# A change to a kernel

A Trainium2 kernel in raw Bass. Each change is traced through the code before it is run; then its result is given, and at the end why.

## The inputs

The reference program's inputs, by name, type and shape:

~~~text
L0_attn_x: float32 [4, 512, 128]
L0_attn_wq: float32 [128, 128]
L0_attn_wk: float32 [128, 128]
L0_attn_wv: float32 [128, 128]
L0_attn_wgq: float32 [128, 64]
L0_attn_wgk: float32 [128, 64]
L0_attn_wgv: float32 [128, 64]
L0_attn_r_out_w: float32 [64, 128]
L0_attn_gate_local_w: float32 [16, 8]
L0_attn_gate_remote_w: float32 [16, 8]
L0_attn_w_out: float32 [128, 128]
L0_ffn_w_gate: float32 [352, 128]
L0_ffn_w_up: float32 [352, 128]
L0_ffn_w_down: float32 [128, 352]
L1_attn_w_q: float32 [128, 1024]
L1_attn_w_k: float32 [128, 1024]
L1_attn_w_v: float32 [128, 1024]
L1_attn_w_u: float32 [1024, 128]
L1_attn_b_u: float32 [128]
L1_ffn_w1_w: float32 [512, 128]
L1_ffn_w1_s: float32 [512]
L1_ffn_w2_w: float32 [512, 128]
L1_ffn_w2_s: float32 [512]
L1_ffn_h1_w: float32 [512, 512]
L1_ffn_h1_s: float32 [512]
L1_ffn_h2_w: float32 [512, 512]
L1_ffn_h2_s: float32 [512]
L1_ffn_w3_w: float32 [128, 512]
L1_ffn_w3_s: float32 [128]
L2_attn_Wqkv: float32 [128, 384]
L2_attn_Wproj: float32 [128, 128]
L2_attn_lambda_q1: float32 [64]
L2_attn_lambda_k1: float32 [64]
L2_attn_lambda_q2: float32 [64]
L2_attn_lambda_k2: float32 [64]
L2_ffn_Wqkv: float32 [6, 128, 3072]
L2_ffn_q_scale: float32 [6, 64]
L2_ffn_k_scale: float32 [6, 64]
L2_ffn_Wo: float32 [6, 1024, 128]
L2_ffn_ln_g: float32 [6, 128]
L2_ffn_ln_b: float32 [6, 128]
L2_ffn_W1: float32 [6, 128, 682]
L2_ffn_b1: float32 [6, 682]
L2_ffn_W2: float32 [6, 341, 128]
L2_ffn_b2: float32 [6, 128]
L3_attn_A: float32 [128, 16, 16]
L3_attn_Bp: float32 [128, 16]
L3_attn_Cp: float32 [128, 16]
L3_attn_Dp: float32 [128]
L3_attn_Wg: float32 [128, 128]
L3_attn_bg: float32 [128]
L3_attn_gamma: float32 [128]
L3_attn_beta: float32 [128]
L3_ffn_wqkv: float32 [2, 128, 1536]
L3_ffn_q_scale: float32 [2, 64]
L3_ffn_k_scale: float32 [2, 64]
L3_ffn_wo: float32 [2, 512, 128]
L3_ffn_ln_g: float32 [2, 128]
L3_ffn_ln_b: float32 [2, 128]
L3_ffn_w1: float32 [2, 128, 682]
L3_ffn_b1: float32 [2, 682]
L3_ffn_w2: float32 [2, 341, 128]
L3_ffn_b2: float32 [2, 128]
~~~

## The kernel

This version passes the check below. Parts that the changes do not touch are left out, as marked.

~~~python
from contextlib import ExitStack
import numpy as np
import concourse.bass as bass
from concourse import mybir
ALU = mybir.AluOpType
ACT = mybir.ActivationFunctionType
F32 = mybir.dt.float32
BF16 = mybir.dt.bfloat16
U32 = mybir.dt.uint32
X = mybir.AxisListType.X
P = 128
BATCH, SEQ, DIM = 4, 512, 128
TILES = BATCH * SEQ // P
TPB = SEQ // P
LN_EPS = 1e-5
# ... lines 16 to 18 left out
        self.sem = stage.sem(name)
        self.per = per
    def at(self, it, k=1):
        return it * self.per + k
# ... lines 23 to 33 left out
        for sem in sems:
            self.nc.sync.sem_clear(sem)
        self.nc.all_engine_barrier()
    def sb(self, name, shape, dt=F32):
        return self.ctx.enter_context(self.nc.sbuf_tensor(f"{self.name}_{name}", shape, dt))
    def bank(self, name, shape=(P, 512), dt=F32):
        return self.ctx.enter_context(self.nc.psum_tensor(f"{self.name}_{name}", list(shape), dt))
    def sem(self, name):
        sem = self.ctx.enter_context(self.nc.semaphore(f"{self.name}_{name}"))
        self.sems.append(sem)
        return sem
    def event(self, name, per=1):
        e = Event(self, name, per)
        self.events.append(e)
        return e
    def restart(self):
        self.clear([e.sem for e in self.events])
def spread(ap, axis, n):
    a = ap.unsqueeze(axis)
    shape = list(a.shape)
    shape[axis] = n
    return a.to_broadcast(shape)
def load_inputs(nc, g, dram):
    with Stage(nc, "load") as st:
        loaded = st.sem("loaded")
# ... lines 59 to 61 left out
            def _(pool):
                pool.memset(g["half"][:, :], -0.5).then_inc(halved, 1)
            @block.sync
            def _(sp):
                sp.dma_start(g["x"][:, :, :], dram["L0_attn_x"].rearrange("b (t p) c -> p (b t) c", p=P)).then_inc(loaded, 16)
                sp.dma_start(g["ident"][:, :], dram["c_ident"]).then_inc(loaded, 16)
                sp.dma_start(g["identb"][:, :], dram["c_identb"]).then_inc(loaded, 16)
                sp.wait_ge(loaded, 3 * 16)
def layer_norm(nc, g, name):
    x, xn, xnT, ident = g["x"], g["xn"], g["xnT"], g["ident"]
    with Stage(nc, name) as st:
        stats = st.sb("stats", [P, TPB, 6])
        mv = st.sb("mv", [P, TPB, 2])
        vare = st.sb("vare", [P, TPB])
        rstd = st.sb("rstd", [P, TPB])
        staged = st.sb("staged", [P, TPB, P])
        turned = st.bank("turned")
        stepped = st.event("stepped", 5)
        rooted = st.event("rooted", 1)
# ... lines 81 to 98 left out
                def _(pool):
                    for t in range(TPB):
                        pool.wait_ge(stepped.sem, stepped.at(t, 3))
                        pool.tensor_tensor(rstd[:, t:t + 1], vare[:, t:t + 1], g["half"][:, 0:1], ALU.pow).then_inc(rooted.sem, 1)
                @block.tensor
                def _(pe):
                    for t in range(TPB):
                        pe.wait_ge(stepped.sem, stepped.at(t, 5))
                        pe.transpose(turned[:, t * P:(t + 1) * P], staged[:, t, :], ident[:, :]).then_inc(turned_up.sem, 1)
                @block.scalar
                def _(act):
                    act.wait_ge(turned_up.sem, TPB)
                    act.activation(xnT[:, bass.ds(b * SEQ, SEQ)], turned[:, :], ACT.Copy)
# ... lines 112 to 119 left out
            def _(act):
                act.activation(u[:, :, :], u[:, :, :], ACT.Silu).then_inc(gated, 1)
            @block.vector
            def _(v):
                v.wait_ge(gated, 1)
                v.tensor_tensor(s[:, :, :], s[:, :, :], u[:, :, :], ALU.mult).then_inc(product, 1)
                v.wait_ge(product, 1)
                v.tensor_tensor(x[:, :, :], x[:, :, :], s[:, :, :], ALU.add)
# ... lines 128 to 132 left out
            def _(sp):
                sp.dma_start(out.rearrange("b (t p) c -> p (b t) c", p=P), g["x"][:, :, :]).then_inc(stored, 16)
                sp.wait_ge(stored, 16)
def transformer(nc, g, dram, name, depth, heads, window, hid, wqkv, qs, ks, wo, ln_g, ln_b, w1, b1, w2, b2):
    HD = 64
    INNER = heads * HD
    NG = heads // 8
# ... lines 140 to 147 left out
    NT = depth * TILES
    ND = 3 if window < HD else 2
    xnT, u, ident, identb = g["xnT"], g["u"], g["ident"], g["identb"]
# ... lines 151 to 154 left out
        part = lambda s, k: (s - k) // NG - 1 if (s - k) % NG == 0 and 0 <= (s - k) // NG - 1 < NT else None
# ... lines 156 to 159 left out
    for now, turn, ahead, tail, ffn, last in slots():
        for kind, n in (("q", ahead), ("k", ahead), ("v", ahead)):
            if n is not None:
                wa_job[kind, n] = len(wa_job)
        for kind, n in (("p0", now), ("p1", now), ("gate", ffn), ("up", ffn), ("q", turn), ("k", turn), ("o", now)):
# ... lines 165 to 181 left out
        nothing = st.sb("nothing", [P, 8 * VD])
        resid = st.sb("resid", [P, BATCH, SEQ + 1])
        resid1 = st.sb("resid1", [P, BATCH, SEQ + 1])
        plain = st.sb("plain", [P, TILES, P])
# ... lines 186 to 202 left out
        stats = st.sb("stats", [P, 6])
        mv = st.sb("mv", [P, 2])
        vare = st.sb("vare", [P, 1])
        rstd = st.sb("rstd", [P, 1])
        ln = st.sb("ln", [P, 2, DIM])
# ... lines 208 to 212 left out
        T = st.bank("T", [P, 2, 512])
        S = st.bank("S", [P, 2, 512])
# ... lines 215 to 241 left out
        y_up = st.event("y_up")
# ... lines 243 to 245 left out
        rooted = st.event("rooted")
# ... lines 247 to 314 left out
                            pool.tensor_tensor(inv[:, n % 2, r, :], ssq[:, n % 2, r, :], g["half"][:, 0:8], ALU.pow).then_inc(inved.sem, 1)
                    if tail is not None:
                        pool.wait_ge(lnd.sem, lnd.at(tail, 3))
                        pool.tensor_tensor(rstd[:, :], vare[:, :], g["half"][:, 0:1], ALU.pow).then_inc(rooted.sem, 1)
# ... lines 319 to 330 left out
                def claim(kind, n):
                    if n:
                        if kind == "v":
                            pe.wait_ge(v_in.sem, v_in.at(n - 1))
                        else:
                            pe.wait_ge(normed.sem, normed.at(n - 1, 1 if kind == "q" else 2))
                    return wa[:, wa_job[kind, n] % 3, :]
# ... lines 338 to 481 left out
                def square(kind, n):
                    r = 0 if kind == "q" else 1
                    act.wait_ge(wa_up.sem, wa_up.at(wa_job[kind, n]))
                    if n:
                        act.wait_ge(summed.sem, summed.at(n - 1, r + 1))
                    act.activation(sq[:, r].rearrange("p h d -> p (h d)"), wa[:, wa_job[kind, n] % 3, :], ACT.Square).then_inc(squared.sem, 1)
# ... lines 488 to 619 left out
            def _(act):
                act.activation(plain[0:64, :, :].rearrange("p t k -> p (t k)").rearrange("p (b s) -> p b s", b=BATCH), resid[0:64, :, 0:SEQ], ACT.Copy).then_inc(plained, 1)
                for k in range(BATCH):
                    act.wait_ge(back_up, k + 1)
                    act.activation(u[:, TPB * k:TPB * k + TPB, :].rearrange("p t c -> p (t c)"), (wa[:, 0], wa[:, 1], T[:, 0], T[:, 1])[k], ACT.Copy)
            @block.vector
            def _(v):
                v.tensor_copy(plain[64:P, :, :].rearrange("p t k -> p (t k)").rearrange("p (b s) -> p b s", b=BATCH), resid[64:P, :, 1:SEQ + 1]).then_inc(plained, 1)
            @block.tensor
            def _(pe):
                pe.wait_ge(plained, 2)
                for k in range(BATCH):
                    bank = (wa[:, 0], wa[:, 1], T[:, 0], T[:, 1])[k]
                    for i in range(TPB):
                        m = pe.transpose(bank[:, i * P:(i + 1) * P], plain[:, TPB * k + i, :], ident[:, :])
                    m.then_inc(back_up, 1)
def attention0(nc, g, d):
    H, HD, LH, WIN, LAT = 16, 8, 8, 32, 64
    G, LG = H // 4, LH // 4
    CHUNK = SEQ // LAT
    BLK = 64
    SPAN = WIN + BLK
# ... lines 642 to 646 left out
    s, ident, xnT = g["s"], g["ident"], g["xnT"]
    with Stage(nc, "a0") as st:
# ... lines 649 to 687 left out
        A = st.bank("A", [P, 2, 512])
        B = st.bank("B", [P, 2, 512])
        EF = st.bank("EF", [P, 2, 512])
        T = st.bank("T", [P, 2, 512])
        banks = [r[:, i, :] for r in (A, B, EF, T) for i in range(2)]
        loaded = st.sem("loaded")
# ... lines 694 to 760 left out
            def _(act):
                act.wait_ge(logit_up, 1)
                act.activation(gates[:, :, :, :].rearrange("p t a h -> p (t a h)"), banks[0], ACT.Sigmoid)
                act.wait_ge(lat_up, 1)
                act.wait_ge(zeroed, 7)
                act.activation(gk[:, :, :].rearrange("p c n -> p (c n)"), banks[1], ACT.Identity, bias=kone[:, 0:1], scale=1.0 / CHUNK)
# ... lines 767 to 776 left out
        for half in range(HALVES):
# ... lines 778 to 1144 left out
def ffn0(nc, g, d):
    HID, BL = 352, 16
    HC = [(c, min(P, HID - c)) for c in range(0, HID, P)]
    u, ident, xn = g["u"], g["ident"], g["xn"]
    MAXN = TPB * HID
    with Stage(nc, "f0") as st:
# ... lines 1151 to 1154 left out
        src = st.sb("src", [P, MAXN])
# ... lines 1156 to 1159 left out
        scale = st.sb("scale", [P, MAXN // BL])
# ... lines 1161 to 1164 left out
        bank = [st.bank(f"bank{i}") for i in range(8)]
        loaded = st.sem("loaded")
        zeroed = st.sem("zeroed")
        STEPS = 14
        def round_fp4(v, stepped, base, signed, sign_at, n):
# ... lines 1170 to 1173 left out
            def step(m):
                nonlocal k
                k += 1
                m.then_inc(stepped.sem, 1)
                v.wait_ge(stepped.sem, k)
# ... lines 1179 to 1192 left out
        stepped = st.event("stepped")
        staged = st.event("staged")
        signed = st.event("signed")
        turned = st.event("turned")
# ... lines 1197 to 1200 left out
            def _(pool):
                pool.memset(wgu[:, :, :, :], 0.0).then_inc(zeroed, 1)
# ... lines 1203 to 1212 left out
            def _(v):
                v.wait_ge(loaded, 5 * 16)
                v.wait_ge(zeroed, 1)
                v.tensor_copy(src[:, 0:NW], wgu[:, :, :, :].rearrange("p a c n -> p (a c n)")).then_inc(staged.sem, 1)
                v.tensor_copy(src[:, NW:NW + HID], wd[:, :]).then_inc(staged.sem, 1)
                v.wait_ge(staged.sem, 2)
                round_fp4(v, stepped, 0, signed, 2, NW + HID)
# ... lines 1220 to 1249 left out
        y_up = st.event("y_up")
# ... lines 1251 to 1309 left out
def attention1(nc, g, d):
    H, HD = 16, 64
    PAIRS = H // 2
# ... lines 1313 to 1317 left out
    s, ident, xnT = g["s"], g["ident"], g["xnT"]
    with Stage(nc, "a1") as st:
# ... lines 1320 to 1335 left out
        R = st.sb("R", [P, 2, SEQ])
        oT = st.sb("oT", [P, 2, SEQ])
        A = st.bank("A", [P, 4, 512])
        T = st.bank("T", [P, 2, 512])
        O = st.bank("O")
        Y = st.bank("Y")
        loaded = st.sem("loaded")
        order, jobs, job_of = [], [], {}
# ... lines 1344 to 1364 left out
        for job in order:
# ... lines 1366 to 1383 left out
        y_up = st.event("y_up")
        y_in = st.event("y_in")
        with nc.Block() as block:
# ... lines 1387 to 1397 left out
            def _(pe):
                def claim(job):
# ... lines 1400 to 1410 left out
                def project(kind, n):
                    bank = claim((kind, n, 0))
                    if kind == "v":
                        half, t = divmod(n % PAIRS, TPB)
# ... lines 1415 to 1463 left out
                def out(n):
# ... lines 1465 to 1468 left out
                    for t in range(TPB):
                        m = pe.matmul(Y[:, t * P:(t + 1) * P], oT[:, n % 2, t * P:(t + 1) * P], wu[:, c, :], start=(c == 0 and t == 0), stop=(c == PAIRS - 1),
                                      skip_group_check=True)
# ... lines 1472 to 1488 left out
            def _(act):
                def exps(n, t):
# ... lines 1491 to 1494 left out
                    for h in range(2):
                        act.activation(p[:, n % 2, h, AT[t]:AT[t] + (t + 1) * P], A[:, 2 * (t % 2) + h, 0:(t + 1) * P], ACT.Exp,
                                       bias=nmax[:, n % 2, t, h:h + 1], accum_out=den[:, n % 2, t, h:h + 1]).then_inc(exped.sem, 1)
                def turned(n, i):
# ... lines 1499 to 1505 left out
                for n in range(-4, UNITS + 4):
# ... lines 1507 to 1529 left out
                    if 0 <= n + 4 < UNITS:
                        b, i = divmod(n + 4, PAIRS)
                        half, t = divmod(i, TPB)
# ... lines 1533 to 1538 left out
            def _(pool):
                for n in range(UNITS):
                    pool.wait_ge(recip.sem, n + 1)
                    if n >= 2:
                        pool.wait_ge(T_up.sem, job_of["R", n - 2, 0] + 1)
                    pool.tensor_copy(rep[:, n % 2, :, :, :].rearrange("p t h e -> p (t h) e"),
                                     spread(rden[:, n % 2, :, :].rearrange("p t h -> p (t h)"), 2, HD)).then_inc(spread_in.sem, 1)
            @block.vector
            def _(v):
# ... lines 1548 to 1552 left out
                def turned(n, i):
# ... lines 1554 to 1592 left out
def ffn1(nc, g, d):
    HID, C = 512, 4
    u, xnT = g["u"], g["xnT"]
    with Stage(nc, "f1") as st:
# ... lines 1597 to 1607 left out
        bank = [st.bank(f"bank{i}") for i in range(8)]
        loaded = st.sem("loaded")
# ... lines 1610 to 1617 left out
        y_up = st.event("y_up", TPB)
# ... lines 1619 to 1634 left out
                def _(pool):
                    pool.tensor_copy(xb[:, :], xnT[:, bass.ds(b * SEQ, SEQ)]).then_inc(xb_in.sem, 1)
# ... lines 1637 to 1676 left out
def attention2(nc, g, d):
# ... lines 1678 to 1688 left out
    s, ident, identb, xnT, att = g["s"], g["ident"], g["identb"], g["xnT"], g["u"]
    with Stage(nc, "a2") as st:
# ... lines 1691 to 1714 left out
        A = st.bank("A", [P, 4, 512])
        B = st.bank("B", [P, 4, 512])
        banks = [A[:, i, :] for i in range(4)] + [B[:, i, :] for i in range(4)]
        loaded = st.sem("loaded")
# ... lines 1719 to 1768 left out
            def _(act):
                for n in range(KR):
                    act.wait_ge(v_proj, n + 1)
                    act.activation(vT.rearrange("p (t r) -> p t r", r=KR)[:, :, n], banks[n], ACT.Copy).then_inc(vg_in, 1)
                act.wait_ge(lamd, 2)
                act.activation(lexp[:, :], lsum[:, :], ACT.Exp).then_inc(lamx, 1)
# ... lines 1775 to 1790 left out
        for half in range(HALVES):
# ... lines 1792 to 1796 left out
            with nc.Block() as block:
# ... lines 1798 to 1820 left out
                def _(act):
                    for n in range(0, NF, 2):
                        act.wait_ge(filled.sem, n + 1)
                        dst, src = place(n)
# ... lines 1825 to 1828 left out
                        else:
                            act.activation(dst, src, ACT.Identity, bias=kone[:, 0:1]).then_inc(even_in.sem, 1)
                @block.vector
                def _(v):
                    for n in range(1, NF, 2):
                        v.wait_ge(filled.sem, n + 1)
                        dst, src = place(n)
# ... lines 1836 to 1839 left out
                        else:
                            v.tensor_scalar(dst, src, kone[:, 0:1], None, ALU.add).then_inc(odd_in.sem, 1)
            jobs, job_of = [], {}
# ... lines 1843 to 1865 left out
            shifted = st.event("shifted" + hn)
# ... lines 1867 to 1872 left out
            with nc.Block() as block:
                @block.tensor
                def _(pe):
                    def claim(kind, u, c):
                        k = job_of[kind, u, c]
                        if k >= 4:
# ... lines 1879 to 1881 left out
                            elif was == "maxima":
                                pe.wait_ge(shifted.sem, shifted.at(m))
# ... lines 1884 to 1902 left out
                    def chunk(u, c):
                        k, j = part_of(c)
                        pe.wait_ge(shifted.sem, shifted.at(u))
# ... lines 1906 to 1946 left out
                def _(act):
                    for u in range(UNITS + 1):
                        for c in range(12):
                            if u < UNITS:
# ... lines 1951 to 1953 left out
                                if c == 0 and u >= 2:
                                    act.wait_ge(B_up.sem, job_of["weigh", u - 2, 0] + 1)
                                at = sum(WIDTH[:k])
                                act.activation(pt[:, u % 2, j, at:at + WIDTH[k]], B[:, b % 4, 0:WIDTH[k]], ACT.Exp).then_inc(exped.sem, 1)
                            if c == 7 and u:
# ... lines 1959 to 1962 left out
                                act.activation(oS[:, (u - 1) % 2, :], B[:, b % 4, :], ACT.Copy).then_inc(o_in.sem, 1)
                @block.gpsimd
                def _(pool):
                    nothing = pool.to_reg(0.0)
                    for u in range(UNITS):
                        for kt, at in ((0, START[0]), (1, START[1]), (3, START[3]), (2, START[2])):
                            pool.wait_ge(exped.sem, exped.at(u, {0: 4, 1: 8, 3: 8, 2: 12}[kt]))
                            tile = pt[:, u % 2, :, at:at + P]
                            pool.affine_select(out=tile, in_=tile, pattern=[[0, GH], [1, P]], compare_op=ALU.is_ge, fill=nothing, base=0, channel_multiplier=-1).then_inc(selected.sem, 1)
                @block.vector
                def _(v):
                    def maxima(u, h):
                        t, pair = tile_of(h)
                        v.wait_ge(scored.sem, scored.at(u, h + 1))
                        v.tensor_reduce(nmax[:, u % 2, t, :].rearrange("p (j e) -> p j e", e=32)[:, 2 * pair:2 * pair + 2, 0],
                                        A[:, 2 * pair:2 * pair + 2, 0:(t + 1) * P], X, ALU.max, negate=True).then_inc(maxed.sem, 1)
                    def shift(u):
                        b = job_of["maxima", u, 0]
                        v.wait_ge(B_up.sem, b + 1)
                        row = Q[:, u].rearrange("p t r -> p (t r)")
                        v.tensor_tensor(row, B[:, b % 4, :], row, ALU.add).then_inc(shifted.sem, 1)
                    def finish(u):
# ... lines 1985 to 1990 left out
                        v.tensor_tensor(on[:, u % 2].rearrange("p j t e -> p t j e"), out[:, :, :, 0:HD], spread(rden[:, u % 2], 3, HD),
                                        ALU.mult).then_inc(normed.sem, 1)
                        v.wait_ge(normed.sem, normed.at(u))
                        for pair in range(2):
                            at = (2 * kv + pair) * HD
                            v.scalar_tensor_tensor(out=att[:, (b0 + bl) * TPB:(b0 + bl + 1) * TPB, at:at + HD], in0=on[:, u % 2, 2 * pair + 1],
                                                   scalar=nlam[:, 0:1], in1=on[:, u % 2, 2 * pair], op0=ALU.mult, op1=ALU.add).then_inc(attended.sem, 1)
                    for u in range(-2, UNITS + 1):
                        for h in range(8):
                            if u + 2 < UNITS:
                                maxima(u + 2, h)
                            if h == 3 and 0 <= u + 1 < UNITS:
                                shift(u + 1)
# ... lines 2004 to 2012 left out
        with nc.Block() as block:
            @block.tensor
            def _(pe):
                for b in range(BATCH):
                    for t in range(TPB):
                        m = pe.transpose(banks[b][:, t * P:(t + 1) * P], att[:, b * TPB + t, :], ident[:, :])
# ... lines 2019 to 2027 left out
                for b in range(BATCH):
                    pe.wait_ge(y2_in.sem, b + 1)
                    for t in range(TPB):
                        m = pe.transpose(banks[4 + b][:, t * P:(t + 1) * P], y2T[:, b, t * P:(t + 1) * P], ident[:, :])
                    m.then_inc(y3_up.sem, 1)
            @block.scalar
            def _(act):
                for b in range(BATCH):
                    act.wait_ge(at_up.sem, b + 1)
                    act.activation(attT[:, b, :], banks[b], ACT.Copy, scale=1.0 - LAMBDA_INIT).then_inc(at_in.sem, 1)
                for b in range(BATCH):
                    act.wait_ge(y2_up.sem, b + 1)
                    act.activation(y2T[:, b, :].rearrange("p (m t) -> p t m", t=TPB), banks[b].rearrange("p (t m) -> p t m", t=TPB),
                                   ACT.Copy).then_inc(y2_in.sem, 1)
            @block.vector
            def _(v):
                for b in range(BATCH):
                    v.wait_ge(y1_up.sem, b + 1)
                    v.tensor_copy(y1[:, b, :, :].rearrange("p t m -> p (t m)"), banks[4 + b]).then_inc(y1_in.sem, 1)
                for b in range(BATCH):
# ... lines 2048 to 2056 stand in the diff
        Bp = st.sb("Bp", [P, N])
        Cp = st.sb("Cp", [P, N])
        Dp = st.sb("Dp", [P, 1])
        wg = st.sb("wg", [P, P])
        bg = st.sb("bg", [P, 1])
# ... lines 2062 to 2091 stand in the diff
                sp.dma_start(A[:, :, :], d["L3_attn_A"]).then_inc(loaded, 16)
                sp.dma_start(Bp[:, :], d["L3_attn_Bp"]).then_inc(loaded, 16)
                sp.dma_start(Cp[:, :], d["L3_attn_Cp"]).then_inc(loaded, 16)
                sp.dma_start(Dp[:, :], d["L3_attn_Dp"].rearrange("(p a) -> p a", a=1)).then_inc(loaded, 16)
                sp.dma_start(wg[:, :], d["t_L3_attn_Wg"]).then_inc(loaded, 16)
# ... lines 2097 to 2246 stand in the diff
    return np.stack([np.where(ok, 0.0, MASKED), np.where(ok & (j >= window), 0.0, MASKED)], 1).astype(np.dtype("bfloat16"))
def program(nc, dram, out):
    with ExitStack() as ctx:
        def keep(name, shape, dt=F32):
            return ctx.enter_context(nc.sbuf_tensor(name, shape, dt))
        g = {
            "x": keep("x", [P, TILES, DIM]),
            "xn": keep("xn", [P, TILES, DIM]),
            "xnT": keep("xnT", [P, TILES * P]),
            "s": keep("s", [P, TILES, DIM]),
            "u": keep("u", [P, TILES, DIM]),
            "half": keep("half", [P, 32]),
            "ident": keep("ident", [P, P]),
            "identb": keep("identb", [P, P], BF16),
        }
        load_inputs(nc, g, dram)
        for layer in range(4):
            layer_norm(nc, g, f"norm{layer}")
            ATTENTION[layer](nc, g, dram)
            FFN[layer](nc, g, dram)
            combine(nc, g, f"combine{layer}")
        store_output(nc, g, out)
def copy_xn(nc, g, name):
    with Stage(nc, name) as st:
        with nc.Block() as block:
            @block.vector
            def _(v):
                v.tensor_copy(g["u"][:, :, :], g["xn"][:, :, :])
# ... lines 2275 to 2282 left out
def rotary_table(window):
    half = np.arange(0, 64, 2, dtype=np.float32)
    inv_freq = (1.0 / np.float32(10000.0) ** (half / 64)).astype(np.float32)
# ... lines 2286 to 2288 left out
    base = ((half + np.float32(0.4 * 64)) / np.float32(1.4 * 64)).astype(np.float32)
    power = (t - SEQ // 2) / np.float32(window // 2)
    scale = (base[None, :] ** power[:, None]).astype(np.float32)
    scale = np.concatenate([scale, scale], -1)
    cos, sin = np.cos(freqs), np.sin(freqs)
    sin = np.concatenate([-sin[:, :32], sin[:, 32:]], -1)
    tab = np.stack([cos * scale * 8, sin * scale * 8, cos / scale, sin / scale])
# ... lines 2296 to 2366 left out
~~~

## The check

Each version is built for the chip and then run in the instruction-level simulator with its race detector on. The run must end, and the outputs must be finite and agree with the reference within bounds. A version can fail by a data race, a semaphore race, a deadlock, NaN or inf, wrong values, a read of memory that it has not written, or a refusal by the build. The simulator fills memory that was never written with NaN and refuses most reads of bytes that still belong to an earlier tile.

## Change 1, to the kernel above

~~~diff
--- before.py
+++ after.py
@@ -2048,9 +2048,12 @@
                     v.wait_ge(y3_up.sem, b + 1)
                     v.tensor_copy(s[:, b * TPB:(b + 1) * TPB, :].rearrange("p t m -> p (t m)"), banks[4 + b])
 def attention3(nc, g, d):
-    N, T = 16, 16
+    N, T, E = 16, 16, 8
+    G = DIM // E
     CH = SEQ // T
     R = BATCH * CH
+    LEVELS = 5
+    SQUARES = 4 + LEVELS - 1
     s, ident, xnT = g["s"], g["ident"], g["xnT"]
     with Stage(nc, "a3") as st:
         A = st.sb("A", [P, N, N])
@@ -2062,30 +2065,80 @@
         gam = st.sb("gam", [P, DIM])
         bet = st.sb("bet", [P, DIM])
         gate = st.sb("gate", [P, TILES * P])
-        xg = st.sb("xg", [P, TILES * P])
+        xg = st.sb("xg", [P, T, R])
         V = st.sb("V", [P, T, N])
-        W = st.sb("W", [P, T + 1, N])
+        W = st.sb("W", [P, N, T + 1])
         h = st.sb("h", [P, T])
-        h0 = st.sb("h0", [P, 1])
-        pw = st.sb("pw", [P, 2, N, N])
-        prod = st.sb("prod", [P, N, N, N])
+        toep = st.sb("toep", [P, T, T])
         tmp = st.sb("tmp", [P, N, N])
-        y = st.sb("y", [P, R, T])
-        U = st.sb("U", [P, N, R])
-        S = st.sb("S", [P, CH + 1, BATCH, N])
-        rec = st.sb("rec", [P, BATCH, N])
-        stats = st.sb("stats", [P, TPB, 6])
-        mv = st.sb("mv", [P, TPB, 2])
-        vare = st.sb("vare", [P, TPB])
-        rstd = st.sb("rstd", [P, TPB])
-        ln = st.sb("ln", [P, TPB, DIM])
-        bank = [st.bank(f"bank{i}") for i in range(8)]
+        power = st.sb("power", [P, 3 + LEVELS - 1, G, P])
+        turned = st.sb("turned", [P, 2, G, P])
+        mV = st.sb("mV", [P, G, P])
+        mW = st.sb("mW", [P, G, P])
+        mT = st.sb("mT", [P, G, P])
+        X0 = st.sb("X0", [P, G, R])
+        Z = st.sb("Z", [P, G, CH + 1, BATCH])
+        stats = st.sb("stats", [P, T, 6])
+        mv = st.sb("mv", [P, T, 2])
+        vare = st.sb("vare", [P, T])
+        rstd = st.sb("rstd", [P, T])
+        back = st.sb("back", [P, T])
+        ln = gate[:, :].rearrange("p (i c) -> p i c", c=DIM)
+        ring = st.bank("ring", [P, 4, 512])
+        Y = st.bank("Y", [P, 4, 512])
+        dx = nc.dram_tensor("a3_dx", (DIM, T, R), F32).ap()
+        dm = nc.dram_tensor("a3_dm", (3, DIM, T, N), F32).ap()
+        ds = nc.dram_tensor("a3_ds", (BATCH * SEQ, DIM), F32).ap()
+        V_STEPS = 1 + 2 * (T - 1)
+        W_STEPS = V_STEPS + 1 + 2 * T
+        H_STEPS = W_STEPS + 3
+        slot = lambda p: p % 2 if p < 4 else p - 2
         loaded = st.sem("loaded")
-        gated_up = st.event("gated_up")
-        sig_in = st.event("sig_in")
-        xg_in = st.event("xg_in")
-        did = st.event("did")
-        powd = st.event("powd")
+        cleared = st.sem("cleared")
+        blocks = st.sem("blocks")
+        gated_up = st.sem("gated_up")
+        sig_in = st.sem("sig_in")
+        xg_in = st.sem("xg_in")
+        xg_out = st.sem("xg_out")
+        xg_back = st.sem("xg_back")
+        stepped = st.sem("stepped")
+        toep_done = st.sem("toep_done")
+        V_out = st.sem("V_out")
+        W_out = st.sem("W_out")
+        toep_out = st.sem("toep_out")
+        V_back = st.sem("V_back")
+        W_back = st.sem("W_back")
+        toep_back = st.sem("toep_back")
+        up = st.event("up")
+        p_in = st.event("p_in", 4)
+        t_in = st.event("t_in", 4)
+        z_in = st.event("z_in", 4)
+        y_up = st.sem("y_up")
+        counted = st.event("counted", T)
+        merged = st.event("merged", T)
+        safe = st.event("safe")
+        rooted = st.event("rooted")
+        shifted = st.event("shifted")
+        applied = st.event("applied", 4)
+        scaled = st.event("scaled")
+        finished = st.event("finished")
+        ln_out = st.sem("ln_out")
+        s_back = st.sem("s_back")
+        jobs = [("turned", 0, q) for q in range(4)]
+        for p in range(1, 5):
+            for q in range(4):
+                jobs += [("power", p, q), ("turned", p, q)]
+        jobs += [("state", 0, q) for q in range(4)]
+        for k in range(LEVELS):
+            for q in range(4):
+                jobs.append(("state", k + 1, q))
+                if 5 + k <= SQUARES:
+                    jobs.append(("power", 5 + k, q))
+                    if 5 + k < SQUARES:
+                        jobs.append(("turned", 5 + k, q))
+        job_of = {job: m for m, job in enumerate(jobs)}
+        done = {"power": p_in, "turned": t_in, "state": z_in}
+        count = lambda kind, p, q: (done[kind].sem, done[kind].at(p - (kind == "power"), q + 1))
         with nc.Block() as block:
             @block.sync
             def _(sp):
@@ -2097,150 +2150,208 @@
                 sp.dma_start(bg[:, :], d["L3_attn_bg"].rearrange("(p a) -> p a", a=1)).then_inc(loaded, 16)
                 sp.dma_start(gam[:, :], d["L3_attn_gamma"].rearrange("(a n) -> a n", a=1).to_broadcast([P, DIM])).then_inc(loaded, 16)
                 sp.dma_start(bet[:, :], d["L3_attn_beta"].rearrange("(a n) -> a n", a=1).to_broadcast([P, DIM])).then_inc(loaded, 16)
-                sp.wait_ge(loaded, 8 * 16)
+                def diagonal(dst, src, landed):
+                    for e in range(E):
+                        sp.dma_start(dst[16 * e:16 * e + 16, :, 16 * e:16 * e + 16], src.rearrange("(g e) a b -> e a g b", e=E)[e]).then_inc(landed, 16)
+                sp.wait_ge(cleared, 1)
+                diagonal(power[:, 0], d["L3_attn_A"], blocks)
+                sp.wait_ge(xg_in, BATCH)
+                sp.dma_start(dx, xg[:, :, :]).then_inc(xg_out, 16)
+                sp.wait_ge(xg_out, 16)
+                sp.dma_start(X0[:, :, :], dx.rearrange("(g e) j r -> (e j) g r", e=E)).then_inc(xg_back, 16)
+                sp.wait_ge(stepped, V_STEPS)
+                sp.dma_start(dm[0], V[:, :, :]).then_inc(V_out, 16)
+                sp.wait_ge(V_out, 16)
+                sp.wait_ge(cleared, 2)
+                diagonal(mV, dm[0], V_back)
+                sp.wait_ge(stepped, W_STEPS)
+                sp.dma_start(dm[1], W[:, :, 1:T + 1]).then_inc(W_out, 16)
+                sp.wait_ge(toep_done, T)
+                sp.dma_start(dm[2], toep[:, :, :]).then_inc(toep_out, 16)
+                sp.wait_ge(W_out, 16)
+                sp.wait_ge(cleared, 4)
+                diagonal(mW, dm[1], W_back)
+                sp.wait_ge(toep_out, 16)
+                diagonal(mT, dm[2], toep_back)
+                for k in range(4):
+                    sp.wait_ge(finished.sem, k + 1)
+                    sp.dma_start(ds.rearrange("(b c i) m -> c b i m", b=BATCH, i=T)[:, :, 4 * k:4 * k + 4, :].rearrange("c b i m -> c b (i m)"),
+                                 gate[:, 4 * k * DIM:4 * (k + 1) * DIM]).then_inc(ln_out, 16)
+                sp.wait_ge(ln_out, 4 * 16)
+                sp.dma_start(s[:, :, :], ds.rearrange("(n p) m -> p n m", p=P)).then_inc(s_back, 16)
+                sp.wait_ge(s_back, 16)
             @block.tensor
             def _(pe):
+                def claim(job):
+                    m = job_of[job]
+                    if m >= 4:
+                        pe.wait_ge(*count(*jobs[m - 4]))
+                    return ring[:, m % 4, :].rearrange("p (g c) -> p g c", g=4)
+                def square(kind, p, q):
+                    if p > 1:
+                        pe.wait_ge(*count("power", p - 1, q))
+                    pe.wait_ge(*count("turned", p - 1, q))
+                    bank = claim((kind, p, q))
+                    plain, other = power[:, slot(p - 1)], turned[:, (p - 1) % 2]
+                    for i in range(4):
+                        at = 4 * q + i
+                        if kind == "power":
+                            m = pe.matmul(bank[:, i, :], other[:, at, :], plain[:, at, :], start=True, stop=True, skip_group_check=True)
+                        else:
+                            m = pe.matmul(bank[:, i, :], plain[:, at, :], other[:, at, :], start=True, stop=True, skip_group_check=True)
+                    m.then_inc(up.sem, 1)
+                def state(k, q):
+                    bank = claim(("state", k, q))
+                    if k == 0:
+                        pe.wait_ge(xg_back, 16)
+                        pe.wait_ge(V_back, E * 16)
+                    else:
+                        pe.wait_ge(*count("power", 3 + k, q))
+                        pe.wait_ge(*count("state", k - 1, q))
+                    for i in range(4):
+                        at = 4 * q + i
+                        if k == 0:
+                            m = pe.matmul(bank[:, i, :], mV[:, at, :], X0[:, at, :], start=True, stop=True, skip_group_check=True)
+                        else:
+                            far = 2 ** (k - 1)
+                            m = pe.matmul(bank[:, i, 0:BATCH * (CH - far)], power[:, slot(3 + k), at, :],
+                                          Z[:, at, 1:CH + 1 - far, :].rearrange("p c b -> p (c b)"), start=True, stop=True, skip_group_check=True)
+                    m.then_inc(up.sem, 1)
                 pe.wait_ge(loaded, 8 * 16)
                 for b in range(BATCH):
-                    pe.matmul(bank[b][:, :], wg[:, :], xnT[:, b * SEQ:(b + 1) * SEQ], start=True, stop=True).then_inc(gated_up.sem, 1)
+                    pe.matmul(Y[:, b, :], wg[:, :], xnT[:, b * SEQ:(b + 1) * SEQ], start=True, stop=True).then_inc(gated_up, 1)
+                pe.wait_ge(blocks, E * 16)
+                for kind, p, q in jobs:
+                    if kind == "state":
+                        state(p, q)
+                    elif p == 0:
+                        bank = claim((kind, p, q))
+                        for i in range(4):
+                            m = pe.transpose(bank[:, i, :], power[:, 0, 4 * q + i, :], ident[:, :])
+                        m.then_inc(up.sem, 1)
+                    else:
+                        square(kind, p, q)
+                    if (kind, p) == ("state", 1) and q == 3:
+                        pe.wait_ge(toep_back, E * 16)
+                        pe.wait_ge(sig_in, BATCH)
+                        for at in range(G):
+                            pe.matmul(Y[:, at // 4, (at % 4) * P:(at % 4 + 1) * P], X0[:, at, :], mT[:, at, :], start=(at % 4 == 0), stop=False,
+                                      skip_group_check=True)
+                pe.wait_ge(W_back, E * 16)
+                for q in range(4):
+                    pe.wait_ge(*count("state", LEVELS, q))
+                    for i in range(4):
+                        at = 4 * q + i
+                        m = pe.matmul(Y[:, q, i * P:(i + 1) * P], Z[:, at, 0:CH, :].rearrange("p c b -> p (c b)"), mW[:, at, :], start=False, stop=True,
+                                      skip_group_check=True)
+                    m.then_inc(y_up, 1)
             @block.scalar
             def _(act):
                 for b in range(BATCH):
-                    act.wait_ge(gated_up.sem, b + 1)
-                    act.activation(gate[:, b * SEQ:(b + 1) * SEQ], bank[b][:, :], ACT.Sigmoid, bias=bg[:, :]).then_inc(sig_in.sem, 1)
+                    act.wait_ge(gated_up, b + 1)
+                    act.activation(gate[:, b * SEQ:(b + 1) * SEQ], Y[:, b, :], ACT.Sigmoid, bias=bg[:, :]).then_inc(sig_in, 1)
+                for m, (kind, p, q) in enumerate(jobs):
+                    if kind == "power":
+                        act.wait_ge(up.sem, m + 1)
+                        act.activation(power[:, slot(p), 4 * q:4 * q + 4, :].rearrange("p g c -> p (g c)"), ring[:, m % 4, :], ACT.Copy).then_inc(p_in.sem, 1)
+                    elif kind == "turned":
+                        act.wait_ge(up.sem, m + 1)
+                        act.activation(turned[:, p % 2, 4 * q:4 * q + 4, :].rearrange("p g c -> p (g c)"), ring[:, m % 4, :], ACT.Copy).then_inc(t_in.sem, 1)
+                act.wait_ge(y_up, 4)
+                y = Y[:, :, :].rearrange("p q x -> p (q x)").rearrange("p (c i) -> p i c", i=T)
+                act.wait_ge(xg_in, BATCH)
+                for k in range(4):
+                    act.wait_ge(shifted.sem, k + 1)
+                    for i in range(4 * k, 4 * k + 4):
+                        act.activation(ln[:, i, :], y[:, i, :], ACT.Identity, bias=back[:, i:i + 1], scale=rstd[:, i:i + 1]).then_inc(applied.sem, 1)
             @block.gpsimd
             def _(pool):
-                pool.wait_ge(loaded, 8 * 16)
+                pool.memset(power[:, 0], 0.0).then_inc(cleared, 1)
+                pool.memset(mV[:, :, :], 0.0).then_inc(cleared, 1)
+                pool.memset(mW[:, :, :], 0.0).then_inc(cleared, 1)
+                pool.memset(mT[:, :, :], 0.0).then_inc(cleared, 1)
+                pool.memset(Z[:, :, 0, :], 0.0).then_inc(cleared, 1)
+                pool.memset(toep[:, :, :], 0.0).then_inc(cleared, 1)
                 for b in range(BATCH):
-                    pool.wait_ge(sig_in.sem, b + 1)
-                    if b:
-                        pool.wait_ge(xg_in.sem, b)
-                    pool.tensor_tensor(xg[:, b * SEQ:(b + 1) * SEQ], xnT[:, b * SEQ:(b + 1) * SEQ], gate[:, b * SEQ:(b + 1) * SEQ],
-                                       ALU.mult).then_inc(xg_in.sem, 1)
+                    pool.wait_ge(sig_in, b + 1)
+                    seq = slice(b * SEQ, (b + 1) * SEQ)
+                    dst = xg[:, :, :].rearrange("p j (c b) -> p b c j", b=BATCH)[:, b]
+                    pool.tensor_tensor(dst, xnT[:, seq].rearrange("p (c j) -> p c j", j=T), gate[:, seq].rearrange("p (c j) -> p c j", j=T),
+                                       ALU.mult).then_inc(xg_in, 1)
+                pool.wait_ge(stepped, H_STEPS)
+                pool.wait_ge(cleared, 6)
+                for j in range(T):
+                    pool.tensor_copy(toep[:, j, j:T], h[:, 0:T - j]).then_inc(toep_done, 1)
+                for k in range(4):
+                    pool.wait_ge(safe.sem, k + 1)
+                    pool.tensor_tensor(rstd[:, 4 * k:4 * k + 4], vare[:, 4 * k:4 * k + 4], g["half"][:, 0:4], ALU.pow).then_inc(rooted.sem, 1)
+                    if k:
+                        pool.wait_ge(scaled.sem, k)
+                        tile = ln[:, 4 * k - 4:4 * k, :]
+                        pool.tensor_tensor(tile, tile, spread(bet[:, :], 1, 4), ALU.add).then_inc(finished.sem, 1)
+                pool.wait_ge(scaled.sem, 4)
+                tile = ln[:, 12:16, :]
+                pool.tensor_tensor(tile, tile, spread(bet[:, :], 1, 4), ALU.add).then_inc(finished.sem, 1)
             @block.vector
             def _(v):
                 n = 0
                 def step(m):
                     nonlocal n
                     n += 1
-                    m.then_inc(did.sem, 1)
-                    v.wait_ge(did.sem, n)
+                    m.then_inc(stepped, 1)
+                    v.wait_ge(stepped, n)
                 v.wait_ge(loaded, 8 * 16)
                 At = A[:, :, :].rearrange("p n m -> p m n")
-                step(v.tensor_copy(V[:, 0, :], Bp[:, :]))
-                step(v.tensor_copy(W[:, 0, :], Cp[:, :]))
+                step(v.tensor_copy(V[:, T - 1, :], Bp[:, :]))
+                for k in range(1, T):
+                    step(v.tensor_tensor(tmp[:, :, :], At, spread(V[:, T - k, :], 1, N), ALU.mult))
+                    step(v.tensor_reduce(V[:, T - 1 - k, :], tmp[:, :, :], X, ALU.add))
+                step(v.tensor_copy(W[:, :, 0], Cp[:, :]))
                 for k in range(1, T + 1):
-                    if k < T:
-                        step(v.tensor_tensor(tmp[:, :, :], At, spread(V[:, k - 1, :], 1, N), ALU.mult))
-                        step(v.tensor_reduce(V[:, k, :], tmp[:, :, :], X, ALU.add))
-                    step(v.tensor_tensor(tmp[:, :, :], A[:, :, :], spread(W[:, k - 1, :], 1, N), ALU.mult))
-                    step(v.tensor_reduce(W[:, k, :], tmp[:, :, :], X, ALU.add))
-                step(v.tensor_tensor(tmp[:, :, :], V[:, :, :], spread(Cp[:, :], 1, T), ALU.mult))
+                    step(v.tensor_tensor(tmp[:, :, :], A[:, :, :], spread(W[:, :, k - 1], 1, N), ALU.mult))
+                    step(v.tensor_reduce(W[:, :, k], tmp[:, :, :], X, ALU.add))
+                step(v.tensor_tensor(tmp[:, :, :], W[:, :, 0:T].rearrange("p n k -> p k n"), spread(Bp[:, :], 1, T), ALU.mult))
                 step(v.tensor_reduce(h[:, :], tmp[:, :, :], X, ALU.add))
-                src = A
-                for k in range(4):
-                    a = A[:, :, :] if k == 0 else pw[:, (k - 1) % 2]
-                    step(v.tensor_tensor(prod[:, :, :, :], spread(a, 2, N), spread(a.rearrange("p n m -> p m n"), 1, N), ALU.mult))
-                    step(v.tensor_reduce(pw[:, k % 2], prod[:, :, :, :], X, ALU.add))
-                step(v.tensor_scalar(h0[:, :], h[:, 0:1], Dp[:, 0:1], 1.0, ALU.add, ALU.add))
-                v.wait_ge(xg_in.sem, BATCH)
-                x = xg[:, :].rearrange("p (r t) -> p r t", t=T)
-                step(v.tensor_scalar(y[:, :, :], x, h0[:, 0:1], None, ALU.mult))
-                for k in range(1, T):
-                    step(v.scalar_tensor_tensor(out=y[:, :, k:T], in0=x[:, :, 0:T - k], scalar=h[:, k:k + 1], in1=y[:, :, k:T],
-                                                op0=ALU.mult, op1=ALU.add))
-                step(v.memset(S[:, 0, :, :], 0.0))
-        st.restart()
-        added = st.event("added")
-        with nc.Fori(0, N // 2) as m:
-            with nc.Block() as block:
-                @block.vector
-                def _(v):
-                    x = xg[:, :].rearrange("p (r t) -> p r t", t=T)
-                    for j in range(T):
-                        if j:
-                            v.wait_ge(added.sem, j)
-                        for k in range(2):
-                            out = U[:, bass.ds(2 * m + k, 1), :].rearrange("p a r -> p (a r)")
-                            vk = V[:, T - 1 - j, bass.ds(2 * m + k, 1)]
-                            if j == 0:
-                                i = v.tensor_scalar(out, x[:, :, j], vk, None, ALU.mult)
-                            else:
-                                i = v.scalar_tensor_tensor(out=out, in0=x[:, :, j], scalar=vk, in1=out, op0=ALU.mult, op1=ALU.add)
-                        i.then_inc(added.sem, 1)
-            st.restart()
-        multiplied = st.event("multiplied", 3)
-        UNROLL = 4
-        with nc.Fori(0, CH // UNROLL) as c:
-            with nc.Block() as block:
-                @block.vector
-                def _(v):
-                    last = pw[:, 1]
-                    Uc = U[:, :, :].rearrange("p n (b c) -> p c b n", b=BATCH)
-                    for k in range(UNROLL):
-                        if k:
-                            v.wait_ge(multiplied.sem, 3 * k)
-                        now = S[:, bass.ds(UNROLL * c + k, 1), :, :].rearrange("p a b n -> p (a b) n")
-                        nxt = S[:, bass.ds(UNROLL * c + k + 1, 1), :, :].rearrange("p a b n -> p (a b) n")
-                        v.tensor_tensor(prod[:, 0:BATCH, :, :], spread(now, 2, N), spread(last.rearrange("p n m -> p m n"), 1, BATCH),
-                                        ALU.mult).then_inc(multiplied.sem, 1)
-                        v.wait_ge(multiplied.sem, 3 * k + 1)
-                        v.tensor_reduce(rec[:, :, :], prod[:, 0:BATCH, :, :], X, ALU.add).then_inc(multiplied.sem, 1)
-                        v.wait_ge(multiplied.sem, 3 * k + 2)
-                        v.tensor_tensor(nxt, rec[:, :, :], Uc[:, bass.ds(UNROLL * c + k, 1), :, :].rearrange("p a b n -> p (a b) n"), ALU.add).then_inc(multiplied.sem, 1)
-            st.restart()
-        with nc.Fori(0, T // 2) as i:
-            with nc.Block() as block:
-                @block.vector
-                def _(v):
-                    yv = y[:, :, :].rearrange("p (b c) t -> p b c t", b=BATCH)
-                    Sv = S[:, 0:CH, :, :].rearrange("p c b n -> p b c n")
-                    for n in range(N):
-                        if n:
-                            v.wait_ge(added.sem, n)
-                        for k in range(2):
-                            out = yv[:, :, :, bass.ds(2 * i + k, 1)].rearrange("p b c a -> p b (c a)")
-                            m = v.scalar_tensor_tensor(out=out, in0=Sv[:, :, :, n], scalar=W[:, bass.ds(2 * i + k + 1, 1), n],
-                                                       in1=out, op0=ALU.mult, op1=ALU.add)
-                        m.then_inc(added.sem, 1)
-            st.restart()
-        yT_up = st.event("yT_up")
-        stepped = st.event("stepped")
-        rooted = st.event("rooted")
-        with nc.Fori(0, BATCH) as b:
-            with nc.Block() as block:
-                @block.gpsimd
-                def _(pool):
-                    pool.tensor_copy(gate[:, 0:SEQ], y[:, bass.ds(b * CH, CH), :].rearrange("p r t -> p (r t)")).then_inc(powd.sem, 1)
-                    pool.wait_ge(stepped.sem, 3)
-                    pool.tensor_tensor(rstd[:, :], vare[:, :], g["half"][:, 0:TPB], ALU.pow).then_inc(rooted.sem, 1)
-                @block.tensor
-                def _(pe):
-                    pe.wait_ge(powd.sem, 1)
-                    for t in range(TPB):
-                        m = pe.transpose(bank[0][:, t * P:(t + 1) * P], gate[:, t * P:(t + 1) * P], ident[:, :])
-                    m.then_inc(yT_up.sem, 1)
-                @block.vector
-                def _(v):
-                    v.wait_ge(yT_up.sem, 1)
-                    for t in range(TPB):
-                        m = v.bn_stats(stats[:, t, :], bank[0][:, t * P:(t + 1) * P])
-                    m.then_inc(stepped.sem, 1)
-                    v.wait_ge(stepped.sem, 1)
-                    for t in range(TPB):
-                        m = v.bn_aggr(mv[:, t, :], stats[:, t, :])
-                    m.then_inc(stepped.sem, 1)
-                    v.wait_ge(stepped.sem, 2)
-                    v.tensor_scalar(vare[:, :], mv[:, :, 1], LN_EPS, None, ALU.add).then_inc(stepped.sem, 1)
-                    v.wait_ge(rooted.sem, 1)
-                    for t in range(TPB):
-                        m = v.tensor_scalar(ln[:, t, :], bank[0][:, t * P:(t + 1) * P], mv[:, t, 0:1], rstd[:, t:t + 1], ALU.subtract, ALU.mult)
-                    m.then_inc(stepped.sem, 1)
-                    v.wait_ge(stepped.sem, 4)
-                    v.tensor_tensor(ln[:, :, :], ln[:, :, :], spread(gam[:, :], 1, TPB), ALU.mult).then_inc(stepped.sem, 1)
-                    v.wait_ge(stepped.sem, 5)
-                    v.tensor_tensor(s[:, bass.ds(b * TPB, TPB), :], ln[:, :, :], spread(bet[:, :], 1, TPB), ALU.add).then_inc(stepped.sem, 1)
-            st.restart()
+                step(v.tensor_scalar(h[:, 0:1], h[:, 0:1], Dp[:, 0:1], 1.0, ALU.add, ALU.add))
+                v.wait_ge(cleared, 5)
+                for k in range(LEVELS + 1):
+                    for q in range(4):
+                        m = job_of["state", k, q]
+                        v.wait_ge(up.sem, m + 1)
+                        bank = ring[:, m % 4, :].rearrange("p (g c) -> p g c", g=4)
+                        four = slice(4 * q, 4 * q + 4)
+                        if k == 0:
+                            v.tensor_copy(Z[:, four, 1:CH + 1, :].rearrange("p g c b -> p g (c b)"), bank).then_inc(z_in.sem, 1)
+                        else:
+                            far = 2 ** (k - 1)
+                            v.wait_ge(*count("state", k - 1, q))
+                            part = Z[:, four, 1 + far:CH + 1, :].rearrange("p g c b -> p g (c b)")
+                            v.tensor_tensor(part, bank[:, :, 0:BATCH * (CH - far)], part, ALU.add).then_inc(z_in.sem, 1)
+                v.wait_ge(y_up, 4)
+                y = Y[:, :, :].rearrange("p q x -> p (q x)").rearrange("p (c i) -> p i c", i=T)
+                def measure(k):
+                    for i in range(4 * k, 4 * k + 4):
+                        v.bn_stats(stats[:, i, :], y[:, i, :]).then_inc(counted.sem, 1)
+                    for i in range(4 * k, 4 * k + 4):
+                        v.wait_ge(counted.sem, i + 1)
+                        v.bn_aggr(mv[:, i, :], stats[:, i, :]).then_inc(merged.sem, 1)
+                    v.wait_ge(merged.sem, 4 * k + 4)
+                    v.tensor_scalar(vare[:, 4 * k:4 * k + 4], mv[:, 4 * k:4 * k + 4, 1], LN_EPS, None, ALU.add).then_inc(safe.sem, 1)
+                def shift(k):
+                    cols = slice(4 * k, 4 * k + 4)
+                    v.wait_ge(rooted.sem, k + 1)
+                    v.scalar_tensor_tensor(out=back[:, cols], in0=mv[:, cols, 0], scalar=-1.0, in1=rstd[:, cols], op0=ALU.mult, op1=ALU.mult).then_inc(shifted.sem, 1)
+                def scale(k):
+                    v.wait_ge(applied.sem, applied.at(k, 4))
+                    tile = ln[:, 4 * k:4 * k + 4, :]
+                    v.tensor_tensor(tile, tile, spread(gam[:, :], 1, 4), ALU.mult).then_inc(scaled.sem, 1)
+                for k in range(6):
+                    if k < 4:
+                        measure(k)
+                    if 1 <= k < 5:
+                        shift(k - 1)
+                    if k >= 2:
+                        scale(k - 2)
 def block_masks(window):
     q, j = np.arange(P)[:, None] % 64, np.arange(window + 64)[None, :]
     ok = (j >= q) & (j <= q + window)
~~~

### Trace

1. The diff by hunk.
- Constants: E=8, G=16, LEVELS=5, SQUARES=8; CH=32 and R=128 as before.
- Buffers: pw, prod, y, U, S, rec, h0 and separate ln go; power (7 slots), turned (2), mV, mW, mT, X0, Z, toep and back arrive. xg becomes [P,T,R], W becomes [P,N,T+1], and ln is a view of gate.
- PSUM: ring (4 banks) and Y (4 banks) replace bank[0..7].
- DRAM scratch dx, dm and ds; many semaphores; a `jobs` list for the ring.
- sync: block-diagonal DMAs, round trips through DRAM, the final transfer into s.
- tensor: squarings, states, Toeplitz and output matmuls. scalar: drains and normalisation. gpsimd: clears, gating, toep, pow, bias add. vector: V/W/h, scan, statistics.
- The Fori loops and their restarts go.

2. Space. Per partition: power 57344, turned 16384, mV/mW/mT 24576, X0 8192, Z 8448, xg 8192, gate 8192, A/V/W/toep/tmp 5184, wg/gam/bet 1536, and under 1.2 KB of small buffers: about 139 KB. Globals add 41856 bytes. The total near 181 KB is well under the roughly 208 KiB the Trainium skill gives as usable (SBUF page). PSUM is exactly eight banks.

3. Does the algebra match the old code? Old V_k[m] = sum over n of A[n,m]V_{k-1}[n]. The new loop starts at V[T-1]=Bp and writes V[T-1-k] from V[T-k], which puts V_{T-1-j} at row j, as the old sum over j used. W_k is unchanged apart from layout. h_k was Cp·V_k; it is now W_k·Bp, equal since V_k=(A^T)^k B and W_k=A^k C. h[0] gains Dp and 1 as h0 did. `toep[:, j, j:T]` gets `h[:, 0:T - j]`, so y_i takes h[i-j]x_j.

4. Matrix orientation. `diagonal` puts channel g*8+e at rows and columns 16e..16e+15 of group g. For "power", lhsT=A^T and rhs=A give A·A; for "turned", lhsT=A and rhs=A^T give the transposed square. State uses lhsT=power, giving (A^16)^T Z, which matches the old recurrence summing now[n]·last[n,m]. Power 4 is A^16; state k uses power 3+k with far=2^(k-1): 1,2,4,8,16. That scan covers 32 chunks. Z[0] is zero and `Z[:, at, 0:CH, :]` is the state entering each chunk. X0 rows (e j), Z rows (e n), and mW from W[:, :, 1:T+1] align.

5. Do slots get overwritten early? slot gives 0,1,0,1,2,3,4,5,6 for p=0..8. Power 2 quarter q goes into slot 0 after its own `up`; readers of power 0 quarter q (turned 0, power 1, turned 1) are earlier on TensorE, whose matmuls complete in order (TensorE page). The same holds for turned with p%2. Slots 2..6 are written once, so states read them undisturbed.

6. Ring counts. `count("power", p, q)` is (p-1)*4+q+1; power 1 q 0 gives 1 and power 8 q 3 gives 32, the number of power jobs. turned p=7 q=3 gives 32; state k=5 q=3 gives 24. Each kind is incremented in job order by one engine. claim at m=4 waits for turned 0 q 0 drained; later m waits for job m-4, whose consumer may be VectorE or ScalarE, and done[kind] selects the right one. `up` is incremented only by TensorE, m+1 after job m.

7. Can this cycle? TensorE's state 0 needs xg_back and V_back. sync reaches them from cleared≥1, xg_in≥4, stepped≥31 and cleared≥2; none depends on state. GpSimd clears, gates, and waits H_STEPS: V 31, W 31+1+32=64, h 67, matching three further steps. VectorE reaches 67 without waiting on others beyond loaded. toep_back, awaited after state 1 q 3, needs toep_done=16, W_STEPS and cleared 4, all independent of later TensorE work. States 0 and 1 were already issued, so VectorE drains them. No cycle there.

8. Tail cycle test. VectorE trips: measure0; measure1, shift0; measure2, shift1, scale0; measure3, shift2, scale1; shift3, scale2; scale3. GpSimd: rooted1; rooted2, wait scaled1; rooted3, wait scaled2; rooted4, wait scaled3; wait scaled4. shift1 needs rooted2, issued before the scaled1 wait. shift2 needs rooted3, behind scaled1, which scale0 gave earlier. shift3 needs rooted4, behind scaled2, given by scale1 earlier. It proceeds; applied 4,8,12,16 follows shifted.

9. Scan in place. State k matmul reads Z[1:CH+1-far] after z_in of k-1; VectorE writes only after that job's up. For k=5, columns 0:64 of each group, matching 16 chunks times 4. Slot 0 zeros come from GpSimd's fifth memset; VectorE waits cleared 5 before its z_in, so TensorE is ordered behind it.

10. Accumulation in Y. Gate matmuls land first; ScalarE reads them; TensorE waits `sig_in` ≥ BATCH before overwriting. In each bank the at%4==0 matmul clears the bits for the whole bank (PSUM page), so the other three column groups overwrite and set bits; the Z matmuls with start=False then add. Quarters are disjoint columns. In the ring every matmul starts afresh and none accumulates, so repeated clearing loses nothing.

11. Unwritten bytes and DRAM. power slot 0, mV, mW and mT are cleared before diagonal DMAs through cleared 1, 2 and 4; each diagonal is awaited at 8*16=128. toep copies wait cleared 6. dx, dm[0..2] and ds are each written and awaited in full before being read. The four ds writes cover i=0..15 and ln_out waits 64. W column 0 is not stored, as intended.

12. gate alias. ScalarE overwrites gate as ln only after xg_in 4, when GpSimd's reads are done. ln[:, i, :] goes ScalarE, VectorE (applied), GpSimd (scaled), DMA (finished). Row r=c*4+b of Y maps to ds row b*512+c*16+i, and s reads token p of tile n, as before.

13. Is the ds transfer legal? Destination is [32,4,512], source [128,512]: same 65536 elements, same order, but different dims. c stride 2048 and b stride 65536 cannot merge, so the destination keeps three dims. The Trainium skill does not say that shapes must be equal; whether the builder compares them is not printed. This stays a risk.

14. Y is read by two engines. After shift0, ScalarE reads y[:, 0..3, :] with step 16 across all four banks, while VectorE goes on to bn_stats of measure2. Nothing orders the two. The bytes differ and both are reads, so no data is changed. The PSUM page says silicon raises a collision even for two reads of one bank and quadrant. Whether the simulator's detector treats read against read that way is not shown; an ordinary race needs a write. This is the largest risk.

15. Weighing. Values, counts, aliases and slot reuse close by the printed waits. Open are the unordered double read of Y in the tail and the unequal dims of the ds DMA. The riskiest new data access is the overwriting of gate by ln, closed by `act.wait_ge(xg_in, BATCH)`. The forecast is a pass, with a bank conflict as the main alternative.

Verdict before the run: it passes the check (chance of passing: 72 in 100).

### Result

The version failed with a data race.

~~~text
PsumBankConflict: PSUM bank conflict (core 0): Activation READ(a3_Y) and the earlier DVE READ(a3_Y) both use PSUM bank 4, partitions 0-31, and nothing orders them: the earlier instruction is DVE instruction #5776 and engine Activation is only synchronized with DVE instructions through #5772.
Prior Instruction I-54586 : DVE BNStats out=[dt.float32@a3_stats_set+66:[[96, 128], [1, 6]]] in=[dt.float32@a3_Y_set+11:[[2048, 128], [16, 128]]]  update:S[a3_counted]++1
Current Instruction I-54277 : ACT Activation wait:S[a3_shifted]>=1 out=[dt.float32@a3_gate_set:[[2048, 128], [1, 128]]] in=[dt.float32@a3_Y_set:[[2048, 128], [16, 128]], dt.float32@a3_back_set:[[16, 128], [1, 1]], dt.float32@a3_rstd_set:[[16, 128], [1, 1]], 0] func=ActivationFunctionType.Identity  update:S[a3_applied]++1
~~~

## Trying a fix

Step 14 found this: `a3_Y`, bank 4, partitions 0-31. The Activation read behind `shifted` ≥ 1 covers DVE only through #5772, while `bn_stats` is #5776. All statistics must precede the first `shift`; a wait on `counted` alone would deadlock through `scale(0)`.

~~~diff
--- before.py
+++ after.py
@@ -2346,11 +2346,11 @@
                     tile = ln[:, 4 * k:4 * k + 4, :]
                     v.tensor_tensor(tile, tile, spread(gam[:, :], 1, 4), ALU.mult).then_inc(scaled.sem, 1)
-                for k in range(6):
+                for k in range(4):
+                    measure(k)
+                for k in range(5):
                     if k < 4:
-                        measure(k)
-                    if 1 <= k < 5:
-                        shift(k - 1)
-                    if k >= 2:
-                        scale(k - 2)
+                        shift(k)
+                    if k:
+                        scale(k - 1)
 def block_masks(window):
     q, j = np.arange(P)[:, None] % 64, np.arange(window + 64)[None, :]
~~~

The first `shifted` increment now follows all sixteen `bn_stats`, whose count `measure(3)` awaits, and VectorE reads `Y` no more. No count or buffer changes. GpSimd's third `pow` waits for `scaled` 1, given by `scale(0)` before `shift(2)`; the fourth likewise has `scale(1)` before `shift(3)`, so no cycle arises. The remaining risk is a fault in the last transfers or in the values, which the stop had hidden. Chance of passing: 87 in 100.

The patched version passed the check.

The run confirms that reordering `measure`, `shift` and `scale` ends the bank conflict and closes the tail without deadlock; the patched version was not run on a chip. It cures the fault. "All statistics must precede the first `shift`" is too strong: `bn_aggr` and the step that writes `vare` do not read Y, and each `bn_stats` needs only an order with each ScalarE read of Y. Putting all `bn_stats` first gives that order. A wait on `applied` for the batch before last, placed before `measure(2)` and `measure(3)` in the old loop, would give it too.

## Why change 1 failed

The deciding rule is in the message, which counts two unordered reads of one bank and partition group by different engines as a conflict; the Trainium skill's PSUM page agrees. Before the change the tail's statistics and its normalising `tensor_scalar` were both VectorE reads of `bank[0]`, so they were not reads by different engines.

A chip would be harmed if the reads met: that page measured ScalarE-read with VectorE-read raising `PSUM_COLLISION` and returning wrong data.

The trace in hindsight. Step 14 found the place and called it the largest risk, but weighed it too lightly. It wrote "The bytes differ and both are reads, so no data is changed". The premise holds, but the conclusion is no protection: the PSUM page it cited says colliding readers mostly get wrong data, reads against reads included. That "an ordinary race needs a write" is true, but the rule on banks is a separate one. Its own finding that "Nothing orders the two" should have decided the forecast, and step 15 ranked it only as an alternative.

Step 13 left the unequal dims of the ds transfer open as a risk. The patched version keeps that DMA unchanged, so the check accepts it. The sums of step 2 (57344 for power, 41856 for the globals) and the counts of steps 6 and 7 (32, 32, 24; 31, 64, 67) recount correctly.

To carry over. When a change lets two engines access one PSUM tensor, list the banks and 32-partition groups that each access touches, and find what orders every pair that shares both, two reads included.
